# A change to a kernel

A Trainium2 kernel in Tile. Each change is traced through the code before it is run; then its result is given, and at the end why.

## The inputs

From the reference program:

~~~python
kernel_name = 'mk_recurrent_d2_jaxref_r8_9585d6'
~~~

The reference program's inputs, by name, type and shape:

~~~text
L0_attn_x: float32 [4, 512, 128]
L0_attn_Wq: float32 [128, 1024]
L0_attn_Wk: float32 [128, 1024]
L0_attn_Wv: float32 [128, 1024]
L0_attn_Wo: float32 [1024, 128]
L0_attn_betas: float32 [1, 16, 1, 64]
L0_attn_memory0: float32 [1, 16, 64, 64]
L0_attn_z0: float32 [1, 16, 1, 64]
L0_ffn_Wr: float32 [128, 8]
L0_ffn_Wg: float32 [8, 128, 64]
L0_ffn_Wu: float32 [8, 128, 64]
L0_ffn_Wd: float32 [8, 64, 128]
L0_ffn_Sg: float32 [128, 128]
L0_ffn_Su: float32 [128, 128]
L0_ffn_Sd: float32 [128, 128]
L0_ffn_expert_bias: float32 [8]
L1_attn_Wq: float32 [128, 128]
L1_attn_bq: float32 [128]
L1_attn_Wk: float32 [128, 128]
L1_attn_bk: float32 [128]
L1_attn_Wv: float32 [128, 128]
L1_attn_bv: float32 [128]
L1_attn_Wo: float32 [128, 128]
L1_attn_bo: float32 [128]
L1_attn_phase_modulators: float32 [16, 16]
L1_attn_interference_weights: float32 [16]
L1_ffn_wg1: float32 [128, 32]
L1_ffn_bg1: float32 [32]
L1_ffn_wg2: float32 [32, 8]
L1_ffn_w_in: float32 [8, 128, 256]
L1_ffn_w_out: float32 [8, 256, 128]
~~~

## The kernel

This version passes the check below. Parts that the changes do not touch are left out, as marked.

~~~python
import math
from contextlib import ExitStack
from types import SimpleNamespace
import numpy as np
import concourse.bass as bass
import concourse.tile as tile
from concourse import bass_isa, mybir
from concourse.masks import make_identity
from concourse._compat import with_exitstack
F32 = mybir.dt.float32
I32 = mybir.dt.int32
BF16 = mybir.dt.bfloat16
# ... lines 13 to 16 left out
PSUM = bass.MemoryType.PSUM
# ... lines 18 to 21 left out
H0, DK, LSEG = 16, 64, 64
# ... lines 23 to 38 left out
HALF = 64
STAND = {
    "q": (((0, 0, 4, 2), (1, 0, 1, 1)), ((0, 1, 4, 2), (1, 1, 2, 1)), ((1, 2, 4, 1),)),
    "k": (((0, 0, 2, 1), (1, 2, 3, 1)), ((0, 2, 4, 1), (1, 3, 4, 1)), ((1, 0, 2, 1),)),
}
MAGIC = 1.5 * 2.0**23
TWO_PI = 6.283185
def channel_weights():
    s = LIMIT * np.cos((np.arange(161) + 0.5) * np.pi / 161)
    a = (1 - np.cos((np.arange(81) + 0.5) * np.pi / 81)) / 2
    parts = [np.exp(f * A * s) for f in (1, 2, 3)] + [s * s, s, np.ones_like(s)]
    c = np.linalg.lstsq(np.stack(parts, 1), np.exp(np.outer(s, a)), rcond=1e-15)[0]
    return np.polynomial.chebyshev.chebfit(2 * a - 1, c.T, POLY).T
def bc(ap, axis, n):
    shape = list(ap.shape)
    return ap.unsqueeze(axis).to_broadcast(shape[:axis] + [n] + shape[axis:])
class Kernel:
    def __init__(self, ctx, tc, ins, out):
        self.ctx, self.tc, self.nc, self.i, self.out = ctx, tc, tc.nc, ins, out
# ... lines 58 to 64 stand in the diff
            eng.dma_start(out=self.x[:, n, :], in_=self.tiles_of(i["L0_attn_x"], n))
        self.wr = pool.tile([P, NE], F32, name="wr")
        nc.gpsimd.dma_start(out=self.wr, in_=i["L0_ffn_Wr"])
        self.ebias = pool.tile([P, NE], F32, name="ebias")
        nc.gpsimd.dma_start(out=self.ebias, in_=i["L0_ffn_expert_bias"].partition_broadcast(P))
        self.sg = pool.tile([P, 128], F32, name="sg")
        nc.gpsimd.dma_start(out=self.sg, in_=i["L0_ffn_Sg"])
        self.su = pool.tile([P, 128], F32, name="su")
        nc.gpsimd.dma_start(out=self.su, in_=i["L0_ffn_Su"])
        self.sd = pool.tile([P, D], F32, name="sd")
        nc.gpsimd.dma_start(out=self.sd, in_=i["L0_ffn_Sd"])
        self.wg = pool.tile([P, NE, F0], F32, name="wg")
        nc.sync.dma_start(out=self.wg, in_=i["L0_ffn_Wg"].rearrange("e d f -> d e f"))
        self.wu = pool.tile([P, NE, F0], F32, name="wu")
        nc.sync.dma_start(out=self.wu, in_=i["L0_ffn_Wu"].rearrange("e d f -> d e f"))
        self.wd = pool.tile([P, NE // 2, D], F32, name="wd")
        nc.sync.dma_start(
            out=self.wd, in_=i["L0_ffn_Wd"].rearrange("(j e) f d -> (e f) j d", e=2)
        )
        self.wqkv = []
        for w in ("Wq", "Wk", "Wv"):
            t = pool_attn.tile([P, H0 * DK], F32, name=f"l0{w}")
            nc.sync.dma_start(out=t, in_=i[f"L0_attn_{w}"])
            self.wqkv.append(t)
        self.wo = pool_attn.tile([P, H0, D], F32, name="l0wo")
        for p in range(2):
            nc.sync.dma_start(
                out=self.wo[p * 64 : p * 64 + 64],
                in_=i["L0_attn_Wo"].rearrange("(c v) d -> v c d", v=DK),
            )
        be = i["L0_attn_betas"][0, :, 0].rearrange("(hp a p) v -> a p hp v", a=2, p=2)
# ... lines 96 to 105 stand in the diff
        z0 = i["L0_attn_z0"][0, :, 0].rearrange("(hp a p) d -> p a d hp", a=2, p=2)
        self.mz = [pool.tile([P, 4, 2, DK + 1], F32, name=f"mz{k}") for k in range(3)]
        self.cap = pool.tile([P, LSEG], F32, name="cap")
        nc.gpsimd.memset(self.cap, CUT)
        for p in range(2):
            half = slice(p * 64, p * 64 + 64)
            for a in range(2):
                nc.gpsimd.dma_start(out=self.mz[0][half, :, a, 0:DK], in_=m0[p, a])
                nc.gpsimd.dma_start(out=self.mz[0][half, :, a, DK], in_=z0[p, a])
            nc.gpsimd.affine_select(
                out=self.cap[half], in_=self.cap[half], pattern=[[1, LSEG]],
                compare_op=ALU.is_ge, fill=NEG, base=0, channel_multiplier=-1,
            )
    def load_memory_any(self, pool):
        nc, i = self.nc, self.i
        self.mz0 = pool.tile([P, 4, 2, DK + 1], F32, name="mz0")
        m0 = i["L0_attn_memory0"][0].rearrange("(hp a p) d v -> p a d hp v", a=2, p=2)
        z0 = i["L0_attn_z0"][0, :, 0].rearrange("(hp a p) d -> p a d hp", a=2, p=2)
        for p in range(2):
            half = slice(p * 64, p * 64 + 64)
            for a in range(2):
                nc.gpsimd.dma_start(out=self.mz0[half, :, a, 0:DK], in_=m0[p, a])
                nc.gpsimd.dma_start(out=self.mz0[half, :, a, DK], in_=z0[p, a])
        self.mask = pool.tile([P, LSEG], F32, name="mask")
        nc.gpsimd.memset(self.mask, 0.0)
        for p in range(2):
            half = self.mask[p * 64 : p * 64 + 64, :]
            nc.gpsimd.affine_select(
                out=half, in_=half, pattern=[[-1, LSEG]], compare_op=ALU.is_ge,
                fill=NEG, base=0, channel_multiplier=1,
            )
    def load_second_any(self, pool, keep):
        nc, i = self.nc, self.i
        for w in ("q", "k"):
            t = pool.tile([P, 4, 4, 32], F32, name=f"l1w{w}")
            nc.gpsimd.memset(t, 0.0)
            src = i[f"L1_attn_W{w}"].rearrange("e (u h d) -> e u h d", u=4, h=4)
            for u in range(4):
                nc.sync.dma_start(out=t[:, u, :, 0:D1], in_=src[:, u])
# ... lines 145 to 153 left out
        nc.gpsimd.dma_start(out=self.bv, in_=i["L1_attn_bv"].partition_broadcast(P))
        self.w1["o"] = keep.tile([P, D], F32, name="l1wo")
        nc.sync.dma_start(out=self.w1["o"], in_=i["L1_attn_Wo"])
    def load_second(self, pool):
        nc, i = self.nc, self.i
        self.w1, self.b1, self.wt, self.bt = {}, {}, {}, {}
        for w in ("q", "k", "v"):
# ... lines 161 to 163 left out
            nc.gpsimd.dma_start(out=flat, in_=i[f"L1_attn_b{w}"].partition_broadcast(P))
            self.wt[w] = pool.tile([P, D], F32, name=f"l1w{w}t")
            self.bt[w] = pool.tile([P, D], F32, name=f"l1b{w}t")
            for to, src in ((self.wt[w], own), (self.bt[w], flat)):
                nc.gpsimd.tensor_copy(
                    to.rearrange("p (m r d) -> p m r d", m=4, r=4),
                    src.rearrange("p (r m d) -> p m r d", m=4, r=4),
# ... lines 171 to 177 left out
        nc.gpsimd.dma_start(out=self.b1["o"], in_=i["L1_attn_bo"].partition_broadcast(P))
        self.pm = pool.tile([P, WL, H1], F32, name="pm")
        nc.gpsimd.dma_start(
            out=self.pm, in_=i["L1_attn_phase_modulators"].partition_broadcast(P)
        )
        self.iw = pool.tile([P, WL], F32, name="iw")
        nc.gpsimd.dma_start(
            out=self.iw, in_=i["L1_attn_interference_weights"].partition_broadcast(P)
# ... lines 186 to 192 left out
        for q in range(4):
            for o in range(2):
                rows = slice(o * 64 + q * WL, o * 64 + (q + 1) * WL)
                nc.gpsimd.dma_start(out=self.pm_hw[rows], in_=phases[o, q])
                nc.gpsimd.dma_start(
                    out=self.iw_hw[rows], in_=i["L1_attn_interference_weights"].unsqueeze(1)
                )
            for j in range(3):
                at = q * 32 + j * 9
                nc.sync.dma_start(out=self.wo_rep[at : at + D1], in_=wo[q])
# ... lines 203 to 223 left out
    def norm_scale(self, mv, rstd, tiles):
        self.act1(rstd[:, tiles], mv[:, tiles, 1], AF.Sqrt, bias=self.eps)
# ... lines 226 to 238 left out
    def act1(self, *args, **kw):
        return self.pin(self.nc.scalar.activation(*args, **kw))
# ... lines 241 to 246 left out
    def begin0(self, pool):
# ... lines 248 to 250 left out
        for at in range(0, 96, 32):
            for sign in (1, -1):
                part = pick[at : at + 32]
# ... lines 254 to 262 left out
        for k in range(2):
            t = pool.tile([P, 4, 96], BF16, name=f"parts{k}")
            nc.gpsimd.memset(t, 0.0)
            self.parts0.append(t)
    def norm_ffn0(self, layer, aside=None):
# ... lines 268 to 270 left out
        with tc.tile_pool(name=f"f0_{layer}", bufs=1) as pool, tc.tile_pool(
            name=f"f0p_{layer}", bufs=1, space=PSUM
        ) as psum:
# ... lines 274 to 280 left out
            def more(n):
# ... lines 282 to 288 left out
            def tiles(b):
                return slice(b * 4, b * 4 + 4)
            def name(what, *at):
                return "_".join(map(str, (what, layer) + at))
# ... lines 293 to 296 left out
            def turned(b):
# ... lines 298 to 300 left out
                self.act1(xnT[b], pt, AF.Copy)
# ... lines 302 to 317 left out
            def shared_h(b):
                pg, pu = hs[b]
                h = pool.tile([P, 4, P], F32, name=name("hs", b), tag="hs", bufs=2)
                self.act1(h, pg, AF.Silu)
                self.vec1(v.tensor_mul(h, h, pu))
                hs[b] = h
            def chosen(b):
# ... lines 325 to 335 left out
                for k in range(2):
                    self.act1(th[:, :, k], d, AF.Tanh, scale=0.5 - k)
                idf = pool.tile([P, 4, 2], F32, name=name("idf", b), tag="idf", bufs=2)
                self.vec1(v.tensor_copy(idf, idx[:, tiles(b), 0:2]))
                at = pool.tile([P, 4, 2, NE], F32, name=name("at", b), tag="at", bufs=2)
                self.vec1(v.tensor_tensor(
                    at, bc(bc(self.iota, 1, 2), 1, 4), bc(idf, 3, NE), ALU.is_equal
                ))
                rw[b] = th, at
            def weights(b):
                th, at = rw[b]
                self.vec1(v.tensor_scalar(th, th, 0.5, 0.5, ALU.mult, ALU.add))
                self.vec1(v.tensor_mul(at, at, bc(th, 3, NE)))
                left, parts = at[:, :, 0], self.parts0[b % 2]
                self.vec1(v.tensor_add(left, left, at[:, :, 1]))
# ... lines 351 to 355 left out
            def spread(b):
# ... lines 357 to 362 left out
                self.act1(part[b], pt[:96], AF.Copy)
            def down(b, j, h, w):
# ... lines 365 to 371 left out
                if j == NE // 2 - 1:
                    self.act1(g0[b], eo[b], AF.Silu)
            first = {(b, 0): [(spread, b)] for b in range(B)}
            then = {
                (0, 0): [(turned, 1), (sums, 2), (more, 1)],
                (0, 1): [(logits, 1), (shared, 1), (chosen, 1)],
                (0, 2): [(shared_h, 1), (weights, 1), (sums, 3)],
                (0, 3): [(self.norm_scale, mv, rstd, slice(8, 16)), (normed, 2)],
# ... lines 380 to 382 left out
                (1, 3): [(turned, 3), (more, 4)],
                (2, 0): [(logits, 3), (shared, 3), (chosen, 3)],
                (2, 1): [(shared_h, 3), (weights, 3)],
                (2, 2): [(more, 4)], (2, 3): [(more, 4)], (3, 0): [(more, 4)],
                (3, 1): [(more, 4)], (3, 2): [(more, 4)], (3, 3): [(more, 99)],
# ... lines 388 to 404 left out
            for b in range(B):
                for j in range(NE // 2):
                    pair = slice(2 * j, 2 * j + 2)
# ... lines 408 to 412 left out
                    self.act1(h, pg, AF.Silu)
# ... lines 414 to 429 left out
    def attn0(self, xnT, g0, stack, psum, between):
        nc, tc = self.nc, self.tc
        halves = [slice(0, 64), slice(64, 128)]
# ... lines 433 to 435 left out
        drams = stack.enter_context(
            tc.tile_pool(name="a0d", bufs=2, space=bass.MemoryType.DRAM)
        )
        gate2 = pool.tile([P, 4, 2, DK], F32, name="gate2", bufs=1)
        self.vec1(nc.vector.tensor_scalar(gate2, self.gate, -0.5, 0.5, ALU.mult, ALU.add))
        self.vec1(nc.vector.tensor_scalar(self.gate, self.gate, 0.5, 0.5, ALU.mult, ALU.add))
        vone = []
        for k in range(4):
            t = pool.tile([P, 4, 2, DK + 1], F32, name=f"vone{k}", bufs=1)
            nc.gpsimd.memset(t[:, :, :, DK : DK + 1], 1.0)
            vone.append(t)
        qkv, vd, attT, seg = {}, {}, {}, {}
# ... lines 448 to 451 left out
        def project(h):
            if h >= 2 * B:
                return []
            qkv[h] = dst = [
# ... lines 456 to 459 left out
            def chunk_v(p, k):
# ... lines 461 to 466 left out
                if h > 1:
                    self.act1(t, ps, AF.Copy)
# ... lines 469 to 473 left out
            def chunk(wi, cq):
                ps = narrow(f"pp{h}_{wi}_{cq}").rearrange("p (c k) -> p c k", c=4)
                for c4 in range(4):
                    c = cq * 4 + c4
                    for p in range(2):
                        self.mm1(
                            ps[halves[p], c4, :],
# ... lines 481 to 483 left out
                view = dst[wi].rearrange("d k (t c) -> d (k t) c", c=16)
                self.act1(
                    view[:, :, cq * 4 : cq * 4 + 4], ps.rearrange("d c k -> d k c"), AF.Copy
# ... lines 487 to 493 left out
        def scores(n):
            q, k = blocks(n, 0), blocks(n, 1)
            ps = wide(f"sc{n}")
            for hp in range(4):
                for p in range(2):
                    for a in range(2):
                        self.mm1(
                            ps[halves[a], p, hp * 64 : hp * 64 + 64],
                            lhsT=k[halves[p], 2 * hp + a, :], rhs=q[halves[p], 2 * hp + a, :],
# ... lines 503 to 510 left out
        def scores_exp(n):
            e = seg[n]["e"]
            self.act1(e, e, AF.Exp, scale=1.0 / math.sqrt(DK))
        def last(n):
            return n % 8 == 7
        def elu_exp(n, w):
            t = pool.tile([P, 8, 64], F32, name=f"elu{w}{n}", tag=f"elu{w}")
            up = pool.tile([P, 8, 64], F32, name=f"up{w}{n}", tag="up")
            self.act1(t, blocks(n, w), AF.Exp)
            self.act1(up, blocks(n, w), AF.Relu)
# ... lines 521 to 529 left out
        def turn(n, src, name):
            ps = narrow(f"{name}{n}").rearrange("p (hp c) -> p hp c", hp=4)
            for hp in range(4):
                self.pin(nc.tensor.transpose(
                    ps[:, hp], src[:, 2 * hp : 2 * hp + 2, :].rearrange("d a j -> d (a j)"),
                    self.ident,
                ))
            return ps.rearrange("p hp (x d) -> p hp x d", x=2)
        def keys(n):
            t = pool.tile([P, 4, 2, DK], F32, name=f"sk{n}", tag="sk")
            self.act1(t, turn(n, seg[n][1], "pk"), AF.Copy)
            seg[n]["sk"] = t
        def values(n):
            for p in range(2):
                src = vd[n // 4][p].rearrange("(s hp r) d -> s r hp d", s=4, hp=4)
                nc.sync.dma_start(out=vone[n % 4][:, :, p, 0:DK], in_=src[n % 4])
        def heads(ps):
            return ps[:, :, 0 : 4 * (DK + 1)].rearrange("p x (y v) -> p x y v", v=DK + 1)
        def over(t):
            return t.rearrange("p (x hp) y d -> p x (hp y) d", x=2)
        def divided(ps, t, r, sums):
            self.vec1(nc.vector.reciprocal(r, sums))
            self.vec1(nc.vector.tensor_tensor(t, heads(ps)[:, :, :, 0:DK], bc(r, 3, DK), ALU.mult))
        def memory(n):
            mz, sq = self.mz[(n % 8 + 1) % 2 + 1 if n % 8 else 0], seg[n][0]
            ps = wide(f"mm{n}")
# ... lines 556 to 563 stand in the diff
            t = seg[n]["t1"] = pool.tile([P, 4, 2, DK], F32, name=f"t1{n}", tag="t1")
            r = pool.tile([P, 2, 4], F32, name=f"rm{n}", tag="rm")
            divided(ps, t.rearrange("p hp y d -> p y hp d"), r, heads(ps)[:, :, :, DK])
            nc.gpsimd.tensor_mul(t, t, self.gate)
        def update(n):
            old = self.mz[(n % 8 + 1) % 2 + 1 if n % 8 else 0]
            new = self.mz[n % 2 + 1]
            sk, v = seg[n]["sk"], vone[n % 4]
            ps = wide(f"mu{n}").rearrange("p a (hp c) -> p a hp c", hp=4)[:, :, :, 0:DK]
            for hp in range(4):
                for a in range(2):
                    for p in range(2):
                        self.mm1(
                            ps[halves[p], a, hp], lhsT=sk[halves[a], hp, p],
                            rhs=v[halves[a], hp, p, 0:DK], start=True, stop=True,
                        )
            nc.gpsimd.tensor_add(
                new[:, :, :, DK].rearrange("d hp a -> d (hp a)"),
                old[:, :, :, DK].rearrange("d hp a -> d (hp a)"), seg[n]["z"],
            )
# ... lines 584 to 604 stand in the diff
                self.vec1(nc.vector.tensor_tensor(
                    self.sums0[:, k], sums, self.sums0[:, k], op
                ))
            t = pool.tile([P, 4, 2, DK], F32, name=f"t2{n}", tag="t2")
            divided(ps, over(t), sums, sums)
            nc.gpsimd.tensor_mul(t, t, gate2)
            nc.gpsimd.tensor_add(t, t, seg[n]["t1"])
            seg[n]["att"] = t
        def attended(n):
            if n % 4 == 0:
                attT[n // 4] = pool.tile([P, 16, 4, 32], F32, name=f"attT{n}", tag="attT")
            ps = narrow(f"pa{n}").rearrange("p (hp c) -> p hp c", hp=4)
            for hp in range(4):
                self.pin(nc.tensor.transpose(
# ... lines 619 to 628 stand in the diff
                for p in range(2):
                    self.mm1(
                        ps[:, p, 0:D], lhsT=attT[h][halves[p], c].rearrange("v s x -> v (s x)"),
                        rhs=self.wo[halves[p], c, :],
                        start=(c == 0), stop=(c == 15),
                    )
            two = slice(h * 2, h * 2 + 2)
            gate = g0[h // 2][:, h % 2 * 2 : h % 2 * 2 + 2, :]
            sg = pool.tile([P, 2, D], F32, name=f"sg{h}", tag="sg")
            self.vec1(nc.vector.tensor_tensor(sg, ps[:, :, 0:D], gate, ALU.mult))
            nc.gpsimd.tensor_add(self.x[:, two, :], self.x[:, two, :], sg)
        nseg = 8 * B
        for n in range(nseg):
            seg[n] = {}
        todo = project(0)
        for i, chunk in enumerate(todo):
            chunk()
            if i == 4:
                elu_exp(0, 1)
# ... lines 648 to 650 left out
            if i == 9:
                keys(0)
# ... lines 653 to 658 left out
        for n in range(nseg):
# ... lines 660 to 663 left out
            more = nxt and not last(n + 1)
            if n + 2 < nseg:
                values(n + 2)
            if more:
# ... lines 668 to 671 left out
                output(n // 4 - 1)
            for chunk in todo[:1]:
                chunk()
            if more:
                elu(n + 1, 1)
            if nxt:
                scores_exp(n + 1)
            memory(n)
            for chunk in todo[1:2]:
                chunk()
            if nxt:
                elu_exp(n + 1, 0)
            if not last(n):
                update(n)
            if nxt:
                elu(n + 1, 0)
            if more:
                key_sums(n + 1)
# ... lines 690 to 700 stand in the diff
    def begin_ffn1(self, pool, psum, layer):
        nc, v = self.nc, self.nc.vector
        mv = pool.tile([P, NT, 2], F32, name=f"mv{layer}")
        rstd = pool.tile([P, NT], F32, name=f"rstd{layer}")
        top = pool.tile([P, NT, 8], F32, name=f"top{layer}")
        idx = pool.tile([P, NT, 8], U32, name=f"idx{layer}")
        gw = pool.tile([P, NT, NE], F32, name=f"gw{layer}")
        xnT, acc, xn, hid, out = {}, {}, {}, {}, {}
        def tiles(b):
            return slice(b * 4, b * 4 + 4)
        def name(what, *at):
            return "_".join(map(str, (what, layer) + at))
        def narrow(what, *at):
            return psum.tile([P, 4, P], F32, name=name(what, *at), tag="t", bufs=2)
        def sums(b):
            self.norm_sums(pool, mv, layer, range(b * 4, b * 4 + 4))
        def scale(first, end):
            self.norm_scale(mv, rstd, slice(first * 4, end * 4))
        def normed(b):
            xn[b] = [self.normed(pool, mv, rstd, layer, b * 4 + k) for k in range(4)]
        def turned(b):
# ... lines 722 to 725 left out
            self.act1(xnT[b], pt, AF.Copy)
        def hidden(b):
# ... lines 728 to 730 left out
            self.act1(hid[b], pg[:G1], AF.Gelu, bias=self.bg1)
        def logits(b):
# ... lines 733 to 739 left out
            self.act1(pb, pb, AF.Exp)
            hid[b] = sm, pb
        def chosen(b):
# ... lines 743 to 752 left out
            at = pool.tile([P, 4, 2, NE], F32, name=name("at", b), tag="at", bufs=2)
            self.vec1(v.tensor_tensor(
                at, bc(bc(self.iota, 1, 2), 1, 4), bc(idf, 3, NE), ALU.is_equal
            ))
            self.vec1(v.tensor_mul(at, at, bc(top[:, tiles(b), 0:2], 3, NE)))
            self.vec1(v.tensor_add(gw[:, tiles(b), :], at[:, :, 0], at[:, :, 1]))
        def up(b, e):
# ... lines 760 to 766 left out
            self.act1(out[b, e].rearrange("p c k t -> p c (k t)"), ps, AF.Gelu)
# ... lines 768 to 788 left out
    def ffn1(self, first, between, begun=False):
        late = None
        for b in range(B):
            for e in range(NE):
                if not (begun and late is None):
                    first.up(b, e)
                for f, *args in between.get((b, e), []):
# ... lines 796 to 800 left out
    def gate1(self, pool, acc, name):
        t = pool.tile([P, 4, D], F32, name=f"th{name}", tag="pr1", bufs=2)
        self.act1(t, acc, AF.Tanh, scale=0.5)
# ... lines 804 to 820 left out
    def heads1(self, pool, keep):
        nc = self.nc
        of = {}
        for each in (32, WL):
            m = pool.tile([P, 4], F32, name=f"of{each}")
            nc.gpsimd.memset(m, 1.0)
            for at in range(0, P, each * 4):
                part = m[at : at + each * 4]
# ... lines 829 to 844 left out
        for slot, at, end, x in (
            (0, 0, SHIFTS, SCALE1**2), (0, 1, 4, SCALE1**2 * 2.0), (1, SHIFTS, SHIFTS + 1, SCALE1),
            (2, SHIFTS + 1, SHIFTS + 2, 1.0 / D1),
        ):
            nc.gpsimd.memset(value[:, slot, at:end], x)
# ... lines 850 to 855 left out
    def mixing1(self, pool, keep, psum):
# ... lines 857 to 861 left out
        of = self.heads1(pool, keep)
# ... lines 863 to 869 left out
        row = pool.tile([n, 1], F32, name="row")
        col = pool.tile([P, n], F32, name="col")
        for t, pattern, step in ((row, [[0, 1]], 1), (col, [[1, n]], 0)):
            nc.gpsimd.iota(
                t, pattern=pattern, base=0, channel_multiplier=step,
# ... lines 875 to 879 left out
        rows = pool.tile([n, WL, H1], F32, name="rows")
        tmp = pool.tile([n, WL, H1], F32, name="rows_t")
        self.vec1(v.tensor_scalar(rows, self.pm[:n], row, 1.0 / math.pi, ALU.mult, ALU.mult))
        yield
        cols = pool.tile([P, 2, n], F32, name="cols")
        tmpc = pool.tile([P, 2, n], F32, name="cols_t")
        self.vec1(v.tensor_tensor(cols, bc(self.pm_hw, 2, n), bc(col, 1, 2), ALU.mult))
        yield
        self.vec1(v.tensor_scalar_mul(cols, cols, 1.0 / math.pi))
        yield
        for turns, t in ((rows, tmp), (cols, tmpc)):
# ... lines 891 to 894 left out
        for out, t in ((rows, tmp), (cols, tmpc)):
            self.act1(out, t, AF.Sin, bias=self.half_pi[: out.shape[0]], scale=-TWO_PI)
# ... lines 897 to 908 left out
        ps = psum.tile([P, 2, WL * H1], F32, name="ownp", tag="t")
        for x in range(2):
            self.mm1(
                ps[:, x], lhsT=own[:, x].rearrange("k q r -> k (q r)"),
                rhs=rows.rearrange("k w h -> k (w h)"), start=True, stop=True,
# ... lines 914 to 922 left out
        self.vec1(v.tensor_tensor(prod, bc(cw, 2, 2), bc(cols, 1, 6), ALU.mult))
# ... lines 924 to 937 left out
        self.act1(self.gate, self.gate, AF.Tanh, scale=0.5)
    def begin1(self):
# ... lines 940 to 944 left out
        for k in range(2):
# ... lines 946 to 950 left out
            self.sets1.append((strip, lin))
        self.rows1 = [keep.tile([P, 4, S], F32, name=f"rows{mm}") for mm in range(2)]
# ... lines 953 to 955 left out
    def prepare1(self, b, xnT, psum, tag):
# ... lines 957 to 1005 left out
        def project(w):
# ... lines 1007 to 1010 left out
            def evict(ps):
                t = pool.tile([P, S], F32, name=f"{w}T{b}", tag=f"{w}T")
                self.act1(t, ps, AF.Identity, bias=self.b1[w])
                return t
            def rest(t):
                if w == "q":
# ... lines 1017 to 1020 left out
                    for m in range(4):
                        dst = [once[m], twice[m, 0:D1], twice[m, D1 : 2 * D1]]
                        for d in dst:
# ... lines 1024 to 1027 left out
                for k in range(3):
# ... lines 1029 to 1034 left out
                    for x, at, end, step in STAND[w][k]:
                        n = len(range(at, end, step))
                        self.dma1(dram[:, x, at:end:step], bc(part, 1, n))
            return pe, rest, evict
        def forms(mm, first):
            heads = range(first, first + 2)
            def pe():
                ps = psum.tile([P, 2, 9], F32, name=f"pl{b}_{mm}_{first}", tag=tag[0], bufs=tag[1])
                for r in heads:
                    for k in range(4):
                        for o in range(2):
                            h = (2 * mm + o) * 4 + r
# ... lines 1047 to 1052 left out
            def rest(ps):
                self.vec1(nc.vector.tensor_tensor(
                    lin[:, mm, first : first + 2, 0:27].rearrange("p r (x d) -> p r x d", x=3),
# ... lines 1056 to 1063 left out
    def operands1(self, b, m):
        nc, now = self.nc, self.now1[b]
        for w in ("k", "q"):
            src = now["parts" + w].rearrange("(m u h d) x i s -> m u (h d x i) s", m=4, u=2, h=2)[m]
            t = self.a1q.tile([P, 2, S], BF16, name=f"{w}_{b}_{m}", tag=f"{w}s", bufs=3)
            self.dma1(t, src.rearrange("u p s -> p u s"))
            now[w, m] = t
    def features1(self, b, mm):
        nc, rows, other, now = self.nc, self.rows1[mm], self.other1, self.now1[b]
        def places(t):
            return t.rearrange("(a j) r s -> a j (r s)", j=8)
        once = now["once"].rearrange("m d r s -> (m d) (r s)")[mm * 16 : mm * 16 + 16]
        for j in range(SHIFTS + 1):
            self.dma1(places(rows)[:, j], once)
        for j in range(SHIFTS):
            for o in range(2):
                src = now["twice"][2 * mm + o, j : j + D1].rearrange("d r s -> d (r s)")
                self.dma1(places(other)[o * D1 : (o + 1) * D1, j], src)
        def products(first):
            for r in range(first, first + 2):
                self.pool1(nc.gpsimd.tensor_mul(rows[:, r], rows[:, r], other[:, r]))
        return [lambda: products(0), lambda: products(2)]
    def bank1(self, b, mm):
        now, psum = self.now1[b], self.a1p
        def pe():
            out = [
                psum.tile([P, S], F32, name=f"b1_{b}_{mm}_{o}", tag="mix", bufs=2)
                for o in range(2)
            ]
            for r in range(4):
                for o in range(2):
                    rows = slice(o * HALF, (o + 1) * HALF)
                    self.mm1(
                        out[o][r * 32 : r * 32 + 32], lhsT=now["lin"][rows, mm, r],
                        rhs=self.rows1[mm][rows, r], start=True, stop=True,
                    )
            return out
        def evict(out):
            for o, ps in enumerate(out):
                t = self.a1.tile([P, S], F32, name=f"bank1_{b}_{mm}_{o}", tag="bank1", bufs=2)
                self.act1(t, ps, AF.Copy)
                self.banks1[b, 2 * mm + o, 1] = t
        return pe, (lambda _: None), evict
    def sums1(self, b, mm):
        psum = self.a1p
        def pe():
            ps = psum.tile([P, S], F32, name=f"den{b}_{mm}", tag="mix", bufs=2)
            for x in range(2):
                for o in range(2):
                    m = 2 * mm + o
# ... lines 1114 to 1119 left out
        def rest(ps):
            t = self.inv1[b, mm] = self.a1.tile([P, S], F32, name=f"inv{b}_{mm}", tag="inv", bufs=1)
            def inverse(half):
                self.vec1(self.nc.vector.reciprocal(t[:, half], ps[:, half]))
            inverse(slice(0, S // 2))
            return lambda: inverse(slice(S // 2, S))
        return pe, rest
    def quotients1(self, b, mm, x):
        psum = self.a1p
        def pe():
            out = []
            for o in range(2):
                ps = psum.tile([P, S], F32, name=f"mix{b}_{mm}_{x}_{o}", tag="mix", bufs=2)
                rows = slice(o * 64, o * 64 + 64)
                self.mm1(
                    ps, lhsT=self.to_mix[rows, x, mm].rearrange("p q r -> p (q r)"),
                    rhs=self.inv1[b, mm][rows], start=True, stop=True,
                )
                out.append(ps)
            return out
        def rest(out):
            for o in range(2):
                m = 2 * mm + o
# ... lines 1143 to 1194 left out
    def end1(self, b, g1):
# ... lines 1196 to 1205 left out
        def cols(k):
            return slice(k * P, (k + 1) * P)
        def sums(k):
            for x in range(2):
                for o in range(2):
                    self.mm1(
                        den[o * 64 : o * 64 + 64, k],
                        lhsT=self.to_den[:, x, 2 + o].rearrange("p q w -> p (q w)"),
                        rhs=self.banks1[b, 2 + o, x][:, cols(k)], start=(x == 0), stop=(x == 1),
                    )
            self.vec1(v.reciprocal(inv[:, k], den[:, k]))
        def mix(k):
# ... lines 1218 to 1222 left out
            for x in range(2):
                for o in range(2):
                    rows = slice(o * 64, o * 64 + 64)
                    self.mm1(
                        ps[o][:, x], lhsT=self.to_mix[rows, x, 1].rearrange("p q r -> p (q r)"),
                        rhs=inv[rows, k], start=True, stop=True,
                    )
            for x in range(2):
                for o in range(2):
                    self.vec1(v.tensor_mul(
                        t[:, x, o], self.banks1[b, 2 + o, x][:, cols(k)], ps[o][:, x]
                    ))
        def output(k):
            po, t = out[k // 2][:, k % 2, 0:D], prods[k]
            parts = [(self.prod1[b, m][:, cols(k)], m) for m in range(2)]
# ... lines 1238 to 1252 left out
    def scores1(self, i, psum, tag, bufs):
# ... lines 1254 to 1259 left out
        for r in range(4):
            rows = slice(r % 2 * HALF, r % 2 * HALF + HALF)
            self.mm1(
                out[r // 2][:, r % 2], lhsT=now["k", m][rows, r // 2, k * P : (k + 1) * P],
                rhs=now["q", m][rows, r // 2], start=True, stop=True,
            )
        return out
    def function1(self, i, f, src, place=None):
        out = []
        for pair in range(2):
# ... lines 1270 to 1273 left out
            if f == 0:
                self.act1(t, src[pair], AF.Exp, scale=SCALE1 * A)
            elif f == 1:
                self.act1(t, src[pair], AF.Square)
            else:
                self.vec1(self.nc.vector.tensor_mul(t, src[0][pair], src[1][pair]))
            out.append(t)
# ... lines 1281 to 1286 left out
    def attn1(self, xnT, g1):
        nc, tc = self.nc, self.tc
        flag = self.late.tile([P, 1], I32, name="flag")
        with tc.tile_pool(name="a1", bufs=2) as self.a1, tc.tile_pool(
            name="a1p", bufs=1, space=PSUM
        ) as self.a1p:
# ... lines 1293 to 1296 left out
            def over_keys(i, f, ex):
# ... lines 1298 to 1300 left out
                at = 18 - 9 * f
                for r in range(4):
                    self.mm1(
                        self.acc[r * 32 : r * 32 + 32],
                        lhsT=self.now1[b]["strip"][:, k, m * 4 + r, at : at + 32],
# ... lines 1306 to 1310 left out
                self.vec1(nc.vector.tensor_copy(t, acc))
                self.banks1[(i - 4) // 16, (i - 4) // 4 % 4, 0] = t
            def mixing(b, t):
                if t in (1, 5, 6, 9) and b == 0:
                    return None
                return {
                    1: lambda: self.sums1(b - 1, 1), 5: lambda: self.quotients1(b - 1, 1, 0),
                    6: lambda: self.quotients1(b - 1, 1, 1), 9: lambda: self.output1(b - 1, g1),
                    8: lambda: self.bank1(b, 0), 10: lambda: self.sums1(b, 0),
                    13: lambda: self.quotients1(b, 0, 0), 14: lambda: self.quotients1(b, 0, 1),
                    15: lambda: self.bank1(b, 1),
                }.get(t, lambda: None)()
            def evicted(waiting):
                return [(rest, evict[0](ps) if evict else ps) for ps, rest, *evict in waiting]
            n = B * 16
            first, second = self.e1
            third = function(0, 2, self.e1)
            ahead = scores(1)
            loads, makes = {}, {}
# ... lines 1330 to 1341 stand in the diff
                b, t = i // 16, i % 16
                if t == 11:
                    self.gate1(pool, g1[b], b)
                if t % 4 == 2:
                    m = t // 4 + (3 if i == 2 else 2)
                    if i != 6 and b + m // 4 < B:
                        self.operands1(b + m // 4, m % 4)
                if t == 0:
                    prep = self.prepare1(b + 1, xnT, psum, ("mix", 2)) if b + 1 < B else {}
                for fb, mm, half in makes.get(i, []):
                    products[fb, mm][half]()
                for fb, mm in loads.get(i, []):
                    if fb == 0:
                        ones, src = (
                            t.rearrange("(a j) r s -> a j (r s)", j=8)[:, SHIFTS + 1]
                            for t in (self.rows1[mm], self.other1)
                        )
                        self.dma1(ones, src)
                    products[fb, mm] = self.features1(fb, mm)
# ... lines 1361 to 1368 left out
                waiting = [(pe(), *more) for pe, *more in filter(None, (prep.get(t), mixing(b, t)))]
# ... lines 1370 to 1383 left out
    def attn0_any(self, xnT, g0):
        nc, tc = self.nc, self.tc
        with tc.tile_pool(name="a0c", bufs=2) as pool, tc.tile_pool(
            name="a0cp", bufs=2, space=PSUM
        ) as psum:
            nc.scalar.activation(self.gate, self.gate, AF.Sigmoid)
            vone = []
            for k in range(3):
                t = pool.tile([P, 4, 2, DK + 1], F32, name=f"vone{k}", bufs=1)
                nc.gpsimd.memset(t[:, :, :, DK : DK + 1], 1.0)
                vone.append(t)
            n_seg = 0
            for b in range(B):
                mz = self.mz0
                for g in range(2):
                    qT, kT, vT, sqT = self.project0_any(pool, psum, xnT, b, g)
                    attT = pool.tile([P, 4, 4, P], F32, name=f"attT{b}_{g}", tag="attT")
                    for s in range(4):
                        mz = self.segment0_any(
                            pool, psum, f"{b}_{g}_{s}", s, qT, kT, vT, sqT, attT, mz,
# ... lines 1404 to 1406 left out
                    cols = attT.rearrange("v s h (r c) -> v (s h r) c", c=16)
                    for p in range(2):
                        n, half = b * 4 + g * 2 + p, slice(p * 64, p * 64 + 64)
                        po = psum.tile([P, D], F32, name=f"po{n}", tag="proj")
                        for c in range(16):
                            nc.tensor.matmul(
                                po, lhsT=cols[half, :, c], rhs=self.wo[half, c, :],
# ... lines 1414 to 1418 left out
    def project0_any(self, pool, psum, xnT, b, g):
        nc = self.nc
        outs = []
        for wi, w in enumerate(self.wqkv):
            dst = pool.tile([P, 32, 64], F32, name=f"pj{b}_{g}_{wi}", tag=f"pj{wi}")
            view = dst.rearrange("d k (t c) -> d (k t) c", c=16)
            for cq in range(4):
# ... lines 1426 to 1435 left out
                src = ps.rearrange("d c k -> d k c")
                if wi == 1:
                    nc.vector.tensor_copy(view[:, :, cq * 4 : cq * 4 + 4], src)
                else:
                    nc.scalar.copy(view[:, :, cq * 4 : cq * 4 + 4], src)
            outs.append(dst)
# ... lines 1442 to 1446 left out
    def segment0_any(self, pool, psum, name, s, qT, kT, vT, sqT, attT, mz, vone, last):
        nc = self.nc
        halves = [slice(0, 64), slice(64, 128)]
        sc = psum.tile([P, 8, 64], F32, name=f"sc{name}", tag="sd")
        for blk in range(8):
            for p in halves:
# ... lines 1453 to 1469 left out
        for hp in range(4):
# ... lines 1471 to 1481 left out
        for hp in range(4):
# ... lines 1483 to 1489 left out
        for p in range(2):
            mm = psum.tile([P, 4, DK + 1], F32, name=f"mm{name}_{p}", tag=f"m{p}", bufs=1)
            for hp in range(4):
                for a in range(2):
                    nc.tensor.matmul(
                        mm[halves[a], hp, :], lhsT=sqT[halves[p], s * 8 + 2 * hp + a, :],
                        rhs=mz[halves[p], hp, a, :], start=True, stop=True,
                    )
            rm = pool.tile([P, 4], F32, name=f"rm{name}_{p}", tag="rm")
            nc.vector.reciprocal(rm, mm[:, :, DK])
            nc.vector.tensor_mul(t2[:, :, p, :], mm[:, :, 0:DK], bc(rm, 2, DK))
        if not last:
            new = pool.tile([P, 4, 2, DK + 1], F32, name=f"mz{name}", tag="mz")
            for a in range(2):
                mu = psum.tile([P, 4, DK + 1], F32, name=f"mu{name}_{a}", tag=f"m{a}", bufs=1)
                for hp in range(4):
                    for p in range(2):
                        nc.tensor.matmul(
                            mu[halves[p], hp, :], lhsT=sk[halves[a], hp, p, :],
                            rhs=vone[halves[a], hp, p, :], start=True, stop=True,
# ... lines 1510 to 1514 left out
        for hp in range(4):
# ... lines 1516 to 1523 left out
        for hp in range(4):
            for p in range(2):
                for a in halves:
# ... lines 1527 to 1532 left out
        nc.vector.tensor_mul(t2, t2, self.gate)
        nc.vector.tensor_add(att, t2, dot)
        pa = psum.tile([P, 4, P], F32, name=f"pa{name}", tag="t")
        for hp in range(4):
# ... lines 1537 to 1539 left out
        nc.scalar.copy(attT[:, s], pa)
        return new
    def project1_any(self, xnT, keep):
        nc, tc = self.nc, self.tc
        self.qk = {}
        with tc.tile_pool(name="p1", bufs=1) as pool, tc.tile_pool(
# ... lines 1546 to 1572 left out
    def attn1_any(self, g1):
        nc, tc = self.nc, self.tc
        tag = "c"
        with tc.tile_pool(name=f"a1{tag}", bufs=2) as pool, tc.tile_pool(
# ... lines 1577 to 1595 left out
    def head1(self, pool, psum, name, n, b, h, comb):
        nc = self.nc
        u, rows = h // 4, slice((h % 4) * 32, (h % 4) * 32 + D1)
        ps = psum.tile([P, S], F32, name=f"s{name}", tag="s")
        nc.tensor.matmul(
            ps, lhsT=self.qk["q"][rows, u, n, :],
            rhs=self.qk["k"][rows, u, b * 4 : b * 4 + 4, :], start=True, stop=True,
        )
        acc = pool.tile([P, S], F32, name=f"acc{name}", tag="acc")
        for w0 in range(0, WL, WC):
            part = f"{name}_{w0}"
            ex = pool.tile([P, WC, S], F32, name=f"ex{part}", tag="ex", bufs=3)
            den = pool.tile([P, WC], F32, name=f"den{part}", tag="den")
            scl = self.scl[:, h, w0 : w0 + WC]
# ... lines 1610 to 1625 left out
            nc.vector.tensor_mul(den, den, self.iw[:, w0 : w0 + WC])
            for w in range(WC):
                if w0 + w == 0:
# ... lines 1629 to 1644 left out
            )
        nc.vector.tensor_copy(comb[:, h * D1 : (h + 1) * D1], pav)
    def run(self):
        nc, tc, ctx = self.nc, self.tc, self.ctx
        self.top = ctx.enter_context(tc.tile_pool(name="top", bufs=1))
        self.eps = self.top.tile([P, 1], F32, name="eps")
        nc.vector.memset(self.eps, EPS)
        self.half_pi = self.top.tile([P, 1], F32, name="half_pi")
        nc.vector.memset(self.half_pi, math.pi / 2.0)
        self.ident = self.top.tile([P, P], F32, name="ident")
        make_identity(nc, self.ident)
        self.iota = self.top.tile([P, NE], F32, name="iota")
        nc.gpsimd.iota(
            self.iota, pattern=[[1, NE]], base=0, channel_multiplier=0,
            allow_small_or_imprecise_dtypes=True,
        )
        self.x = self.top.tile([P, NT, D], F32, name="x")
        late = self.late = ctx.enter_context(tc.tile_pool(name="late", bufs=1))
        with tc.tile_pool(name="wf1", bufs=1) as wf1, tc.tile_pool(name="f1", bufs=1) as f1:
# ... lines 1664 to 1670 stand in the diff
            with tc.tile_pool(name="ap", bufs=1, space=PSUM) as psum:
                first = self.begin_ffn1(f1, psum, 1)
                left = self.attn0(xnT, g0, stack, psum, {
                    18: [(first.sums, 0)], 19: [(first.sums, 1)],
                    20: [(first.scale, 0, 2), (first.normed, 0)],
                    21: [(first.turned, 0), (first.normed, 1)],
                    22: [(first.turned, 1), (first.hidden, 0), (first.hidden, 1)],
                    23: [(first.logits, 0), (first.logits, 1), (first.chosen, 0)],
                    24: [(first.chosen, 1)], 30.5: [(first.up, 0, 0)],
                })
                second, prep = ExitStack(), []
                def begin():
                    stack.close()
                    keep, a1q, dram = (
                        tc.tile_pool(name="a1k", bufs=1, side="right"),
                        tc.tile_pool(name="a1q", bufs=1, side="right"),
                        tc.tile_pool(name="a1d", bufs=2, space=bass.MemoryType.DRAM),
                    )
                    self.keep1, self.a1q, self.a1d = map(second.enter_context, (keep, a1q, dram))
# ... lines 1690 to 1695 left out
                between = {
# ... lines 1697 to 1703 left out
                for k in range(11):
                    between[1 + (5 + k) // NE, (5 + k) % NE] = [(prepare,)]
                between[B - 1, NE - 1] = [(self.opening1, psum, "w", 3)]
                self.ffn1(first, between, True)
# ... lines 1708 to 1712 left out
    def run_any(self):
        tc = self.tc
        with tc.tile_pool(name="wf1c", bufs=1) as wf1:
            self.load_experts(wf1)
            with tc.tile_pool(name="w0c", bufs=1) as w0:
                self.load_first(w0, w0)
                self.load_memory_any(w0)
                xnT, g0 = self.norm_ffn0(2)
                self.attn0_any(xnT, g0)
            with tc.tile_pool(name="f1c", bufs=1) as pool, tc.tile_pool(
# ... lines 1723 to 1734 left out
        with tc.tile_pool(name="keep", bufs=1) as keep:
            with tc.tile_pool(name="l2c", bufs=1) as pool:
# ... lines 1737 to 1741 left out
def kernel_body(ctx: ExitStack, tc: tile.TileContext, ins: dict, out: bass.AP):
    Kernel(ctx, tc, ins, out).run()
_OUTS = [((4, 512, 128), "float32")]
def kernel(**inputs):
# ... lines 1746 to 1750 left out
    for name in inputs:
        a = _np.ascontiguousarray(inputs[name])
        arrays[f"in_{name}_dram"] = a
        args[name] = nc.dram_tensor(
# ... lines 1755 to 1764 left out
~~~

## The check

Each version is built for the chip and then run in the instruction-level simulator with its race detector on. The run must end, and the outputs must be finite and agree with the reference within bounds. A version can fail by a data race, a semaphore race, a deadlock, NaN or inf, wrong values, a read of memory that it has not written, or a refusal by the build. The simulator fills memory that was never written with NaN and refuses most reads of bytes that still belong to an earlier tile. Tile gives a tile its slot at its first write; tiles of one tag take their slots in the order in which the code first writes them, while other ready work may be reordered; a deadlock over slots is found when the kernel is built.

## Change 1, to the kernel above

~~~diff
--- before.py
+++ after.py
@@ -58,7 +58,7 @@
     def tiles_of(self, x, n):
         b, g, p = n // 4, (n // 2) % 2, n % 2
         return x[b].rearrange("(g q p t) d -> g p q t d", g=2, q=32, p=2, t=4)[g, p]
-    def load_first(self, pool, pool_attn):
+    def load_first(self, pool, pool_attn, crossed=False):
         nc, i = self.nc, self.i
         for n in range(NT):
             eng = nc.scalar if n in (1, 3, 5, 7) else nc.sync
@@ -96,10 +96,14 @@
         self.gate = pool_attn.tile([P, 4, 2, DK], F32, name="gate")
         for p in range(2):
             for a in range(2):
-                nc.gpsimd.dma_start(
-                    out=self.gate[a * 64 : a * 64 + 64, :, p, :],
-                    in_=be[a, p].partition_broadcast(64),
-                )
+                for x in range(2):
+                    rows, cols = (a, slice(x, 4, 2))
+                    if crossed:
+                        rows, cols = (a + x) % 2, slice(2 * a, 2 * a + 2)
+                    nc.gpsimd.dma_start(
+                        out=self.gate[rows * 64 : rows * 64 + 64, cols, p, :],
+                        in_=be[a, p, x:4:2].partition_broadcast(64),
+                    )
     def load_memory(self, pool):
         nc, i = self.nc, self.i
         m0 = i["L0_attn_memory0"][0].rearrange("(hp a p) d v -> p a d hp v", a=2, p=2)
@@ -556,8 +560,9 @@
             for hp in range(4):
                 for p in range(2):
                     for a in range(2):
+                        at = (2 * a + hp // 2) * (DK + 1)
                         self.mm1(
-                            ps[halves[a], p, hp * (DK + 1) : (hp + 1) * (DK + 1)],
+                            ps[halves[(a + hp) % 2], p, at : at + DK + 1],
                             lhsT=sq[halves[p], 2 * hp + a, :], rhs=mz[halves[p], hp, a, :],
                             start=True, stop=True,
                         )
@@ -584,21 +589,19 @@
             self.vec1(nc.vector.tensor_tensor(
                 new[:, :, :, 0:DK], old[:, :, :, 0:DK], ps.rearrange("d a hp v -> d hp a v"), ALU.add
             ))
-        def attend(n, between):
+        def attend(n):
             e, v = seg[n]["e"], vone[n % 4]
             ps = wide(f"dot{n}")
-            for turn in range(2):
-                for hp in range(2):
-                    for p in range(2):
+            for u in range(2):
+                for p in range(2):
+                    for hp in (2 * u, 2 * u + 1):
                         for a in range(2):
-                            bank, at = (turn + a) % 2, (hp * 2 + p) * (DK + 1)
+                            at = (2 * u + p) * (DK + 1)
                             self.mm1(
-                                ps[halves[a], bank, at : at + DK + 1],
-                                lhsT=e[halves[a], p, bank * 2 + hp, :],
-                                rhs=v[halves[a], bank * 2 + hp, p, :], start=True, stop=True,
+                                ps[halves[(a + hp) % 2], a, at : at + DK + 1],
+                                lhsT=e[halves[a], p, hp, :], rhs=v[halves[a], hp, p, :],
+                                start=True, stop=True,
                             )
-                if turn == 0:
-                    between()
             sums = pool.tile([P, 2, 4], F32, name=f"rd{n}", tag="rd")
             self.vec1(nc.vector.tensor_scalar_max(sums, heads(ps)[:, :, :, DK], SUM_MIN / 2))
             for k, op in ((0, ALU.max), (1, ALU.min)):
@@ -619,10 +622,11 @@
                     ps[:, hp, :], seg[n]["att"][:, hp].rearrange("i p v -> i (p v)"),
                     self.ident,
                 ))
-            self.act1(
-                attT[n // 4][:, :, n % 4],
-                ps.rearrange("p hp (x c) -> p c (hp x)", c=16), AF.Copy,
-            )
+            src = ps.rearrange("p (a u) (h t c) -> p c a u h t", a=2, h=2, c=16)
+            dst = attT[n // 4][:, :, n % 4].rearrange("p c (u y t) -> p c u y t", u=2, y=4)
+            for h in range(2):
+                for a in range(2):
+                    self.act1(dst[:, :, :, (a + h) % 2 * 2 + a], src[:, :, a, :, h], AF.Copy)
         def output(h):
             ps = wide(f"po{h}")
             for c in range(16):
@@ -690,11 +694,13 @@
             for chunk in todo[2:each]:
                 chunk()
             todo = todo[each:]
-            if more and n:
+            if more:
                 keys(n + 1)
             for f, *args in between.get(n - 0.5, []):
                 f(*args)
-            attend(n, (lambda: attended(n - 1)) if n else (lambda: keys(1)))
+            attend(n)
+            if n:
+                attended(n - 1)
             for f, *args in between.get(n, []):
                 f(*args)
         return [lambda: attended(nseg - 1), lambda: output(2 * B - 1)]
@@ -1330,12 +1336,12 @@
             for fb in range(B):
                 at = fb * 16
                 for mm, load, make in (
-                    (0, at - 7 if fb else 1, at - 4 if fb else 3),
-                    (1, at + (1 if fb else 5), at + (6 if fb else 8)),
+                    (0, at - 5 if fb else 1, (at - 2, at - 1) if fb else (3, 3)),
+                    (1, at + (1 if fb else 4), (at + 6, at + 7)),
                 ):
                     loads.setdefault(load, []).append((fb, mm))
                     for half in range(2):
-                        makes.setdefault(make + half, []).append((fb, mm, half))
+                        makes.setdefault(make[half], []).append((fb, mm, half))
             waiting, late, prep, products = [], [], {}, {}
             large = self.large1(flag)
             for i in range(n):
@@ -1664,7 +1670,7 @@
             stack = ExitStack()
             w0 = stack.enter_context(tc.tile_pool(name="w0", bufs=1))
             with tc.tile_pool(name="wf0", bufs=1) as wf0:
-                self.load_first(wf0, w0)
+                self.load_first(wf0, w0, True)
                 xnT, g0 = self.norm_ffn0(0, lambda pool, psum: self.mixing1(pool, late, psum))
                 self.load_memory(w0)
             self.load_experts(wf1)
~~~

### Trace

1. The diff, in order.
 - `load_first` gains `crossed`. Each of the four DMAs into `gate` [P,4,2,DK] becomes two, over `be[a, p, x:4:2]`.
 - `memory`: output half becomes `(a + hp) % 2`, and the column slot becomes `2 * a + hp // 2` in bank `p` of `mm{n}`.
 - `attend`: output half `(a + hp) % 2`, bank `a`, slot `2u + p` of `dot{n}`. The `between` callback goes.
 - `attended`: one ACT copy from `pa{n}` to `attT` becomes four.
 - Segment loop: `keys(n + 1)` also runs at n = 0 before `attend`, and `attended(n - 1)` follows `attend(n)`.
 - `attn1`: the steps for loads and makes of `rows1`/`other1` move.
 - `run` passes `True`; `run_any` does not.

2. Gate, crossed. For (a, x) the destination is half `(a + x) % 2`, columns `2a, 2a+1`; the source heads are hp = x, x+2. So head (hp, a, p) lands at half (a+hp)%2, slot 2a + hp//2. Is every cell written? a=0 fills slots 0,1: x=0 in half 0, x=1 in half 1. a=1 fills slots 2,3: x=0 in half 1, x=1 in half 0. All 2 halves × 4 slots × 2 p are covered once. Shapes: source [2,64] broadcast to [64,2,64], destination [64,2,64], last dimension contiguous. Uncrossed: half a, slots x, x+2 from heads x, x+2, which is the former layout, so `attn0_any` still gets what it multiplies by.

3. `memory`. Does it use the same layout? Writes go to half (a+hp)%2, bank p, slot 2a+hp//2. Half 0: a=0 gives hp 0,2 in slots 0,1; a=1 gives hp 1,3 in slots 2,3. Half 1: a=0 gives hp 1,3 in slots 0,1; a=1 gives hp 0,2 in slots 2,3. All 4×65 = 260 columns of both halves and banks are written, so `heads(ps)` reads no unwritten PSUM. `divided` writes through "p hp y d -> p y hp d", so t1[:, slot, p] lines up with `self.gate`.

4. `memory`, PSUM. The Trainium skill's PSUM page says different row tiles may not write one bank at the same time. Row tile is `halves[p]` and the bank is p, so each bank sees one row tile. Every matmul is a complete group (`start=True, stop=True`), so cleared written-bits in neighbouring columns cost no partial sum.

5. `attend`. Trips: u=0, p=0, hp=0: a=0 writes half 0 bank 0, a=1 half 1 bank 1. hp=1: a=0 half 1 bank 0, a=1 half 0 bank 1, all at slot 0. Last, u=1, p=1, hp=3: a=0 half 1 bank 0 slot 3, a=1 half 0 bank 1 slot 3. For each (half, bank) one hp of each u exists, with two p: four slots filled. `over(t)` maps bank x, slot 2u+p to t[:, 2x+u, p], so head (hp,a,p) sits at half (a+hp)%2, slot 2a+hp//2. That equals t1, gate and gate2. Operands `e[halves[a], p, hp, :]` and `v[halves[a], hp, p, :]` are the old ones with bank*2+hp renamed.

6. `attend`, bank conflict. The removed callback stood where the row tile of each bank changed. Is separation still needed? Row tile `halves[a]` now writes only bank a for the whole call, so two row tiles never meet in a bank. This closes without the callback. `sums0` takes an elementwise max and min of [P,2,4]; permuted places do not alter its shape.

7. `attended`. The transpose gives ps[(p v), slot, i], i = h*64 + t*16 + c. `src` splits slot into a*2+u and i into (h t c), 2·4·16 = 128. Old destination index was hp*8 + a*4 + t. With hp = 2u + x this is u*16 + (2x + a)*4 + t, so y must be 2x + a. From h = (a+x)%2, x = (a+h)%2, and the code writes `(a + h) % 2 * 2 + a`. The four pairs (h,a) give y = 0, 3, 2, 1: (0,0)→0, (0,1)→3, (1,0)→2, (1,1)→1. All 32 columns are written before `output` reads them. Both sides are [P,16,2,4]: partition plus three free dimensions, steps 1/128/16 in PSUM and 128/16/1 in SBUF, fp32, read by ScalarE, which may read PSUM.

8. Order in the loop. Could `keys(1)` before `attend(0)` read something unwritten? It reads `seg[1][1]`; `elu(n + 1, 1)` runs under `if more:` earlier in the same trip, with more true at n = 0. `update(0)`, the last reader of `seg[0]["sk"]`, also precedes it.

9. Does the late `attended(n - 1)` close a slot cycle? `t2{n}` is now first written before the transposes reading `t2{n-1}` are traced. The a0 pool's bufs are in a left-out line; `gate2` and `vone` override with `bufs=1`, pointing to a default above one. Even with one slot, the DVE write would wait only for transposes of pa{n-1} on TensorE, which follow the dot{n} matmuls; those need `e` and `vone`, not t2{n}. Wide and narrow first writes keep their order: dot, then pa. `attended(3)` still runs at trip 4, and the last `attended` is still in the returned list.

10. `attn1` schedule. `other1` is shared by both mm. fb=0: mm0 loads at 1 and makes both halves at 3; mm1 loads at 4 and makes at 6, 7. So does the load at 4 overwrite operands still unread? In code both products are at 3, so Tile orders the write after them. fb=1: mm0 loads at 11, makes 14, 15; mm1 loads 17, makes 22, 23. fb=3: 43, 46, 47, then 49, 54, 55. No make precedes its load, so `products[fb, mm]` exists.

11. `rows1` readers. `bank1(b, 0)` is at t = 8; the next mm0 load is at t = 11, after it, and the makes at 14, 15 precede the next t = 8. `bank1(b, 1)` at t = 15 follows makes at 6, 7, and the next load is t = 1. For fb=0 the ones row is copied from `other1` at SHIFTS+1, which loads (j below SHIFTS) never write. The `once`/`twice` data are read later than before for fb>0 mm0; for fb=0 mm1 at 4, after mm0's load at 1 already read the same DRAM tiles. The DMAs' waits for data point only to accesses traced earlier, so no ring of such waits appears.

12. Weighing. The riskiest access is the four-way copy in `attended` against the crossed layout; it closes with `(a + h) % 2 * 2 + a`, matching `halves[(a + hp) % 2]` in both writers and the crossed gate. The second risk, row tiles sharing a bank, closes with bank index `a`. No fault was found in the printed lines; left-out pool sizes remain the small uncertainty. The forecast is a pass.

Verdict before the run: it passes the check (chance of passing: 90 in 100).

### Result

The version passed the check.

## Why change 1 passed

A near version failed with a data race:

~~~text
PsumBankConflict: PSUM bank conflict (core 0): PE WRITE(dot0_1223) and the earlier PE WRITE(dot0_1223) both use PSUM bank 7, partitions 0-31, and nothing orders them: the earlier instruction is PE instruction #398 and engine PE is only synchronized with PE instructions through #389. PSUM collision: two Tensor Engine matmuls from different row tiles (stationary operands at SBUF partitions 64 and 0, tiling mode 64x64) write the same PSUM bank quadrant (partitions 0-63 and 0-63) without ordering. The PE array runs different row tiles of one tiling mode concurrently; on trn2 this is NRT error 1004 (PSUM_COLLISION) at 4 or more fp32 columns per matmul and silently wrong sums at 1-2 columns.
[cut]
~~~

From that version to this one (the hunks that bear on the fault; 6 others are left out):

~~~diff
--- before.py
+++ after.py
@@ -587,19 +590,17 @@
                 new[:, :, :, 0:DK], old[:, :, :, 0:DK], ps.rearrange("d a hp v -> d hp a v"), ALU.add
             ))
-        def attend(n, between):
+        def attend(n):
             e, v = seg[n]["e"], vone[n % 4]
             ps = wide(f"dot{n}")
-            for turn in range(2):
+            for u in range(2):
                 for p in range(2):
-                    for hp in range(2):
+                    for hp in (2 * u, 2 * u + 1):
                         for a in range(2):
-                            bank, at = (turn + a) % 2, (hp * 2 + p) * (DK + 1)
+                            at = (2 * u + p) * (DK + 1)
                             self.mm1(
-                                ps[halves[(a + hp) % 2], bank, at : at + DK + 1],
-                                lhsT=e[halves[a], p, bank * 2 + hp, :],
-                                rhs=v[halves[a], bank * 2 + hp, p, :], start=True, stop=True,
+                                ps[halves[(a + hp) % 2], a, at : at + DK + 1],
+                                lhsT=e[halves[a], p, hp, :], rhs=v[halves[a], hp, p, :],
+                                start=True, stop=True,
                             )
-                if turn == 0:
-                    between()
             sums = pool.tile([P, 2, 4], F32, name=f"rd{n}", tag="rd")
             self.vec1(nc.vector.tensor_scalar_max(sums, heads(ps)[:, :, :, DK], SUM_MIN / 2))
~~~

The place most easily broken is `attend`: output halves now alternate with `(a + hp) % 2`, so each row tile (`lhsT=e[halves[a], ...]`) writes both partition halves. What keeps it right is the bank index `a` in `ps[halves[(a + hp) % 2], a, at : at + DK + 1]`: bank 0 sees only operands at partition 0, bank 1 only those at 64.

The near version kept `bank = (turn + a) % 2` with the same alternating halves. In turn 0 bank 1 is written from partition 64, in turn 1 from partition 0, and both turns reach both halves. The message reports this for `dot0`: operands at 64 and 0, partitions 0-63 twice, bank 7. The exact pair of trips is likely one from each turn, since within a turn each bank has one row tile. There `between()`, which is `keys(1)` at n = 0 if the call is still that of the kernel before the change (the near version's call is not printed), did not order them: the PE was synchronized only through #389, and the earlier write is #398.

The kernel before the change shared banks too, but wrote `ps[halves[a], bank, ...]`, so each row tile kept to its own half. The deciding rule is in the message and the PSUM page; AWS's text there speaks of the whole bank, the page's measurement and the message of bank × quadrant.

On a chip. No chip run of this version is shown, and a pass in the simulator leaves that open.

The trace in hindsight. The forecast was right. Step 6 decided it: `halves[a]` as row tile writes only bank a, so the removed callback is not needed for separation. Step 4 made the same check for `memory`, with row tile `halves[p]` and bank p. The recounts hold: y = 0, 3, 2, 1 in step 7, and loads and makes 11, 14, 15, 17, 22, 23, 43, 46, 47, 49, 54, 55 in step 10. Step 9 guessed at a left-out pool size ("a default above one") but also argued the case of one slot; the pass settles, for this build, that no slot cycle arises.

To carry over. When a change moves TensorE outputs to other partition halves, list for each PSUM bank and quadrant the row tiles (start partitions of the operands) that write it. A callback traced between two groups of matmuls is not in itself an ordering between their row tiles.
